# A change to a kernel

A Trainium2 kernel in raw Bass. Each change is traced through the code before it is run; then its result is given, and at the end why.

## The inputs

The reference program's inputs, by name, type and shape:

~~~text
x: float32 [16, 128, 128]
ctx_768: float32 [16, 77, 96]
mask_BxS_bf1: bool [16, 128]
mask_BxS2_bf1: bool [16, 77]
g_xattn: float32 [2]
g_ffn: float32 [2]
L0_xattn_Wq: float32 [128, 128]
L0_xattn_Wk: float32 [96, 128]
L0_xattn_Wv: float32 [96, 128]
L0_xattn_W_film_in: float32 [128, 256]
L0_xattn_b_film_in: float32 [256]
L0_xattn_W_film_out: float32 [128, 256]
L0_xattn_b_film_out: float32 [256]
L0_xattn_g_norm_in: float32 [128]
L0_xattn_b_norm_in: float32 [128]
L0_xattn_g_norm_out: float32 [128]
L0_xattn_b_norm_out: float32 [128]
L0_xattn_g_ffn: float32 [128]
L0_xattn_b_ffn: float32 [128]
L0_xattn_W1: float32 [128, 512]
L0_xattn_b1: float32 [512]
L0_xattn_W2: float32 [512, 128]
L0_xattn_b2: float32 [128]
L0_xattn_log_dt: float32 [128]
L0_xattn_A_re: float32 [128, 64]
L0_xattn_A_im: float32 [128, 64]
L0_xattn_C_re: float32 [128, 64]
L0_xattn_C_im: float32 [128, 64]
L0_xattn_D_skip: float32 [128]
L0_xattn_mod_gate: float32 []
L0_ffn_Wr: float32 [128, 8]
L0_ffn_br: float32 [8]
L0_ffn_W1: float32 [8, 128, 512]
L0_ffn_b1: float32 [8, 512]
L0_ffn_W2: float32 [8, 512, 128]
L0_ffn_b2: float32 [8, 128]
L1_xattn_wq: float32 [128, 128]
L1_xattn_bq: float32 [128]
L1_xattn_wk: float32 [96, 128]
L1_xattn_bk: float32 [128]
L1_xattn_wv: float32 [96, 128]
L1_xattn_bv: float32 [128]
L1_xattn_wo: float32 [128, 128]
L1_xattn_bo: float32 [128]
L1_ffn_Wqkv: float32 [6, 128, 3072]
L1_ffn_q_scale: float32 [6, 64]
L1_ffn_k_scale: float32 [6, 64]
L1_ffn_Wo: float32 [6, 1024, 128]
L1_ffn_ln_g: float32 [6, 128]
L1_ffn_ln_b: float32 [6, 128]
L1_ffn_W1: float32 [6, 128, 682]
L1_ffn_b1: float32 [6, 682]
L1_ffn_W2: float32 [6, 341, 128]
L1_ffn_b2: float32 [6, 128]
~~~

## The kernel

This version passes the check below. Parts that the changes do not touch are left out, as marked.

~~~python
from contextlib import ExitStack
import numpy as np
import concourse.bass as bass
from concourse import mybir
F32 = mybir.dt.float32
I32 = mybir.dt.int32
U8 = mybir.dt.uint8
BF16 = mybir.dt.bfloat16
ALU = mybir.AluOpType
ACT = mybir.ActivationFunctionType
AX = mybir.AxisListType
B = 16
T = 128
D = 128
S2 = 77
DC = 96
EPS = 1e-5
BIG = 1.0e30
GONE = -3.0e38
H0, DH0 = 4, 32
TOPK = 32
HID = 4 * D
NS = 64
NJ, NI = 16, 8
TURN = 6.283185
ROUND = 1.5 * 2.0 ** 23
NE, FE = 8, 512
GB = 4
NG = B // GB
H1, DH1 = 16, 8
SCALE1 = float(1.0 / np.sqrt(DH1))
SPANS = [(0, 5), (5, 5), (10, 6)]
DEPTH = 6
NH = 16
E = 64
WINDOW = 32
INNER = NH * E
FF = int(D * 4 * 2 / 3)
QK_SCALE = 8.0
FC = 3
W_QKV, W_O, W_1, W_2 = 0, 3 * INNER, 3 * INNER + INNER, 3 * INNER + INNER + 2 * FF
W_ALL = W_2 + FC * D
R_G, R_B, R_B1, R_B2, R_QS, R_KS = 0, D, 2 * D, 2 * D + 2 * FF, 3 * D + 2 * FF, 3 * D + 2 * FF + 2 * E
R_ALL = R_KS + 2 * E
def offsets(*sizes):
    at, o = {}, 0
    for name, n in sizes:
        at[name] = (o, n)
        o += n
    return at, o
N_CONST = 11
R0_AT, R0_ALL = offsets(("g_in", D), ("b_in", D), ("g_ffn", D), ("b_ffn", D), ("g_out", D), ("b_out", D), ("b2", D), ("film", 4 * D),
                        ("br", NE), ("bo", D), ("gates", 4), ("mod", 1), ("log_dt", D), ("dskip", D), ("experts", NE))
W0_AT, W0_ALL = offsets(("Wq", 128), ("film", 512), ("W1", HID), ("W2", HID), ("Wr", NE), ("wq1", 128), ("wo1", 128), ("k0", 128), ("v0", 128),
                        ("k1", 128), ("v1", 128), ("Fc", 128), ("Fs", 128), ("Gc", 128), ("Gs", 128), ("are", 128), ("aim", 128), ("cre", 128),
                        ("cim", 128), ("hm0", H0), ("hm1", H1), ("j", NJ), ("i", NI))
C_AT, C_ALL = offsets(("b1", 4), ("bq", 1), ("mb1", 4 * NE), ("m0", 1), ("m1", 1), ("-m0", 1), ("-m1", 1), ("off", 1), ("nz", 1), ("z", 1))
RSQRT_MAGIC = float(0x5F3759DF)
RSQRT_STEPS = 3
RSQRT = ["shift", "guess"] + [f"{s}{i}" for i in range(RSQRT_STEPS) for s in ("square", "half", "newton")]
SETUP = [
    "dta_re", "dta_im", "turns", "cos_turns", "cos_whole", "cos_frac", "sin_turns", "sin_whole", "sin_frac", "e_re", "e_im",
    "e_re_less_1", "c_e_rr", "c_e_ii", "num_re", "c_e_ri", "c_e_ir", "num_im", "a_rr", "a_ii", "a_abs2", "a_inv", "scale", "n_a_rr",
    "n_a_ii", "dc_re_num", "dc_re", "n_a_ir", "n_a_ri", "dc_im_num", "dc_im", "row_cos_0", "row_cos", "row_sin_0", "row_sin",
    "sin_i_turns", "cos_i_turns", "cos_i_whole", "cos_i_frac", "sin_i_whole", "sin_i_frac", "wave_j_turns", "wave_j_off",
    "wave_j_whole", "wave_j_frac", "arg_i", "arg_j", "cos_i_mag", "sin_i_mag", "row_i_cos", "row_i_sin", "row_i", "power_j", "rows",
    "f_cos", "f_sin", "f_half", "f_flip", "text_mask", "context_mask",
]
class Steps:
    def __init__(self, sem, names, lead=1):
        self.sem, self.names, self.lead, self.turn = sem, names, lead, 0
    def start(self):
        return self.lead * len(self.names)
    def at(self, name, n):
        return n * len(self.names) + (self.start() + self.names.index(name) + 1)
    def step(self, name):
        assert self.names[self.turn % len(self.names)] == name, (name, self.names[self.turn % len(self.names)])
        self.turn += 1
        return 1
def pipeline(eng, body, depth, count, base):
    for t in range(depth - 1):
        body([(t - s, base + (t - s)) if s <= t else None for s in range(depth)])
    with eng.Fori(depth - 1, count) as i:
        body([(i - s, i - s + base) if s else (i, i + base) for s in range(depth)])
    for t in range(count, count + depth - 1):
        body([(t - s, base + (t - s)) if t - s < count else None for s in range(depth)])
def rsqrt(dve, S, n, pre, y, h, v):
    yi, vi = y.bitcast(I32), v.bitcast(I32)
    dve.tensor_scalar(yi, vi, 1, None, ALU.logical_shift_right).then_inc(S.sem, S.step(pre + "shift"))
    dve.wait_ge(S.sem, S.at(pre + "shift", n))
    dve.tensor_scalar(yi, yi, -1.0, RSQRT_MAGIC, ALU.mult, ALU.add).then_inc(S.sem, S.step(pre + "guess"))
    last = "guess"
    for i in range(RSQRT_STEPS):
        dve.wait_ge(S.sem, S.at(pre + last, n))
        dve.tensor_tensor(h, y, y, ALU.mult).then_inc(S.sem, S.step(pre + f"square{i}"))
        dve.wait_ge(S.sem, S.at(pre + f"square{i}", n))
        dve.scalar_tensor_tensor(h, h, -0.5, v, ALU.mult, ALU.mult).then_inc(S.sem, S.step(pre + f"half{i}"))
        dve.wait_ge(S.sem, S.at(pre + f"half{i}", n))
        dve.scalar_tensor_tensor(y, h, 1.5, y, ALU.add, ALU.mult).then_inc(S.sem, S.step(pre + f"newton{i}"))
        last = f"newton{i}"
NORM = ["stats", "aggr", "eps"] + RSQRT + ["xn"]
def normalise(dve, S, n, pre, out, x, N, s_pass):
    stats, mv, vv, rr, rh = N[:, 0:6], N[:, 6:8], N[:, 8:9], N[:, 9:10], N[:, 10:11]
    dve.sem_inc(s_pass, 1)
    dve.bn_stats(stats, x).then_inc(S.sem, S.step(pre + "stats"))
    dve.wait_ge(S.sem, S.at(pre + "stats", n))
# ... lines 107 to 114 left out
def flamingo(nc, a, out):
    with ExitStack() as ctx:
        def sb(name, shape, dt=F32):
            return ctx.enter_context(nc.sbuf_tensor(name, shape, dt))
        def sem(name):
            return ctx.enter_context(nc.semaphore(name))
        def steps(name, names, lead=1):
            return Steps(sem(name), names, lead)
        X = sb("X", [T, B, D])
        XD = sb("XD", [T, B, D])
        XS = sb("XS", [T, B, D])
        ident = sb("ident_sb", [128, 128])
        zeros = sb("zeros", [128, 128])
        identb = sb("identb_sb", [128, 128], BF16)
        band = sb("band_sb", [128, 4, 128], BF16)
        rope = sb("rope_sb", [128, 4, E])
        arena = sb("arena", [128, 18 * 1024])
        taken = [0]
        def part(*shape, at=None):
            n = int(np.prod(shape))
            o = taken[0] if at is None else at
            taken[0] = o + n
            assert taken[0] <= 18 * 1024
            ap = arena[:, o:o + n]
            if len(shape) == 2:
                return ap.rearrange("p (a b) -> p a b", a=shape[0])
            if len(shape) == 3:
                return ap.rearrange("p (a b c) -> p a b c", a=shape[0], b=shape[1])
            return ap
        WL = sb("WL", [128, 2, W_ALL])
        RL = sb("RL", [128, 2, R_ALL])
        RT = sb("RT", [128, 2, 4, E])
# ... lines 147 to 164 left out
        on = part(INNER)
# ... lines 166 to 168 left out
        CO = sb("CO", [128, C_ALL])
        CX = sb("CX", [DC + 1, B, S2])
# ... lines 171 to 177 left out
        KF = sb("KF", [128, 3, 128])
        CB = sb("CB", [T, B, NE])
        N1 = sb("N1", [T, 11])
        N2 = sb("N2", [T, 11])
        def w0(name, n=None, k=128):
            o, m = W0_AT[name]
            return W0[0:k, o:o + (n or m)]
        def r0(name):
            o, m = R0_AT[name]
            return R0[:, o:o + m]
        def co(name, i=0):
            o, m = C_AT[name]
            return CO[:, o + i:o + i + 1]
        MW1 = part(NE, FE, at=0)
        MW2 = part(NE, 4, 128, at=4096)
        FO = part(B, 2 * D, at=8192)
        U = part(B, D, at=12288)
# ... lines 195 to 198 left out
        KS = XD[:].rearrange("p b d -> p (b d)")[:, 0:1024].rearrange("p (i d) -> p i d", i=NI)
        KT = sS[:, 15 * 128:16 * 128]
# ... lines 201 to 219 left out
        ACC = XD
        XTA = part(B, T, at=8192)
# ... lines 222 to 232 left out
        pA = ctx.enter_context(nc.psum_tensor("pA", [128, 2, 512], F32))
        pB = ctx.enter_context(nc.psum_tensor("pB", [128, 2, 512], F32))
        pC = ctx.enter_context(nc.psum_tensor("pC", [128, 2, 512], F32))
        pD = ctx.enter_context(nc.psum_tensor("pD", [128, 2, 512], F32))
        def heads(p):
            return p[:].rearrange("p b (h e) -> p (b h) e", e=E)
        def blocks(p):
            return p[:].rearrange("p b (c t) -> p (b c) t", t=128)
        def flat(p):
            return p[:].rearrange("p b n -> p (b n)")
        ld = sem("ld")
        ldc = sem("ldc")
        s_w = [sem("w_even"), sem("w_odd")]
        s_zero = sem("zeroed")
# ... lines 247 to 259 left out
        GT = steps("tables_pool", ["qc", "qs", "kc", "ks"])
        NF = sb("NF", [T, 11])
        xn = sb("xn", [T, D])
        xg = sb("xg", [T, D])
        xb = sb("xb", [T, D])
        xnT = sb("xnT", [D, T])
# ... lines 266 to 305 left out
        V4a = steps("moe_norm_dve", NORM)
        P4b = steps("moe_route_pe", ["xT", "lg"])
        A4b = steps("moe_route_act", ["xT_out"])
        G4b = steps("moe_route_pool", ["keep"])
        V4c = steps("moe_top_dve", ["lb", "max", "idx", "idxf", "gap", "den", "w0", "w1", "c0", "c1", "cb", "keep"])
        A4c = steps("moe_top_act", ["exp"])
        P4d = steps("moe_bias_pe", ["cT", "bb"])
        A4d = steps("moe_bias_act", ["cT_out"])
        V4d = steps("moe_bias_dve", ["acc"])
        pe_experts = [f"h{e}{c}" for c in range(4) for e in [0]]
        for e in range(1, NE + 1):
            pe_experts += ([f"h{e}{c}" for c in range(4)] if e < NE else []) + [f"y{e - 1}"]
        P4e = steps("expert_pe", pe_experts)
        A4e = steps("expert_act", [f"g{e}{c}" for e in range(NE) for c in range(4)])
        V4e = steps("expert_dve", [f"acc{e}" for e in range(NE)])
        V5a = steps("x1_norm_dve", ["x_in"] + NORM)
        P5b = steps("x1_score_pe", ["xT", "q", "k", "S"])
        A5b = steps("x1_score_act", ["xT_out", "q_out", "k_out"])
        G5b = steps("x1_score_pool", ["kbd"])
        V5c = steps("x1_soft_dve", ["max", "sub", "sum", "inv"])
        A5c = steps("x1_soft_act", ["exp"])
        G5d = steps("x1_out_pool", ["cx"])
        P5d = steps("x1_out_pe", ["v", "PT0", "PT1", "O", "oT", "y"])
        A5d = steps("x1_out_act", ["v_out", "pT0", "oT_out"])
        V5d = steps("x1_out_dve", ["pT1", "o_n", "yb", "x_out"])
        V5e = steps("x1_next_dve", NORM)
        G5e = steps("x1_next_pool", ["xs"])
        VF = steps("final_dve", ["x"])
        front = (V1a, P1b, A1b, V1b, A1c, V1c, P1d, A1d, V1d, G1d, P2a, V2a, P2b, A2b, V3a, G3a, P3b, A3b, P3c, V3c, G3c,
                 V3d, V4a, P4b, A4b, G4b, V4c, A4c, P4d, A4d, V4d, P4e, A4e, V4e, V5a, P5b, A5b, G5b, V5c, A5c, G5d, P5d, A5d, V5d, V5e, G5e, VF)
        def after(eng, last, *done):
            for S in done:
                eng.wait_ge(S.sem, S.at(S.names[-1], last))
        q = [sS[:, 128 * i:128 * i + 128] for i in range(15)]
        (dt, dta_re, dta_im, turns, cos, sin, e_re, e_im, mag, num_re, num_im, scale, dc_re, dc_im, spare) = q
        are, aim, cre, cim = w0("are"), w0("aim"), w0("cre"), w0("cim")
        SV = steps("setup_dve", SETUP, lead=0)
        SA = steps("setup_act", ["dt", "gates", "cos", "sin", "mag", "cos_i", "sin_i", "wave_j", "mag_i", "mag_j"], lead=0)
        block = ctx.enter_context(nc.Block())
        def shifted(sp, b):
            return XS[1:T, b, D // 2:D], XD[0:T - 1, b, D // 2:D]
        @block.sync
        def _(sp):
            sp.dma_start(ident[:], a["ident"]).then_inc(ldc, 16)
            sp.dma_start(identb[:], a["identb"]).then_inc(ldc, 16)
            sp.dma_start(band[:], a["band"].rearrange("p (a b) -> p a b", a=4)).then_inc(ldc, 16)
            sp.dma_start(rope[:], a["rope"].rearrange("p (a b) -> p a b", a=4)).then_inc(ldc, 16)
            sp.dma_start(W0[:], a["w0"]).then_inc(ldc, 16)
            sp.dma_start(R0[:], a["r0"].partition_broadcast(128)).then_inc(ldc, 16)
            sp.dma_start(CO[:], a["cols"]).then_inc(ldc, 16)
            sp.dma_start(CX[:], a["ctx"].rearrange("p (b s) -> p b s", b=B)).then_inc(ldc, 16)
            sp.dma_start(b2m[:], a["b2m"]).then_inc(ldc, 16)
            sp.dma_start(tm8[:], a["tmask"]).then_inc(ldc, 16)
            sp.dma_start(vm8[:], a["vmask"]).then_inc(ldc, 16)
            sp.dma_start(X[:], a["x"].rearrange("b t d -> t b d")).then_inc(s_x, 16)
            sp.dma_start(MW1[:], a["mw1"].rearrange("p (e f) -> p e f", e=NE)).then_inc(s_mw, 16)
            sp.dma_start(MW2[:], a["mw2"].rearrange("p (e c d) -> p e c d", e=NE, c=4)).then_inc(s_mw, 16)
            sp.wait_ge(s_ks, 1)
            for i in range(NI):
                sp.dma_start(KT[NJ * i:NJ * i + NJ, :], KS[0:NJ, i, :]).then_inc(s_kt, 16)
            for l in range(2):
                sp.dma_start(WL[:, l, :], a["w_l1"][l]).then_inc(s_w[l], 16)
                sp.dma_start(RL[:, l, :], a["r_l1"][l].partition_broadcast(128)).then_inc(s_w[l], 16)
            def x1(u):
                if u[4]:
                    b, n = u[4]
                    sp.wait_ge(V5e.sem, V5e.at("xn", n))
                    sp.sem_inc(s_pass, 1)
                    sp.wait_ge(s_shx, n * 16 + 16)
                    dst, src = shifted(sp, b)
                    sp.sem_inc(s_pass, 1)
                    sp.dma_start(dst, src).then_inc(s_shx, 16)
            pipeline(sp, x1, 5, B, 0)
            def attn(u):
                if u[1]:
                    b, n = u[1]
                    sp.wait_ge(AV2.sem, AV2.at("x_out", n))
                    sp.sem_inc(s_pass, 1)
                    dst, src = shifted(sp, b)
                    sp.wait_ge(s_sh, n * 16 + 16)
                    sp.sem_inc(s_pass, 1)
                    sp.dma_start(dst, src).then_inc(s_sh, 16)
            def ffn(u):
                if u[3]:
                    b, n = u[3]
                    sp.wait_ge(FV4.sem, FV4.at("x_out", n))
                    sp.sem_inc(s_pass, 1)
                    dst, src = shifted(sp, b)
                    sp.wait_ge(s_shf, n * 16 + 16 * B)
                    sp.sem_inc(s_pass, 1)
                    sp.dma_start(dst, src).then_inc(s_shf, 16)
            def layer(base):
                pipeline(sp, attn, 2, B, base)
                pipeline(sp, ffn, 4, B, base)
# ... lines 400 to 422 left out
        def _(pool):
# ... lines 424 to 434 left out
            pool.wait_ge(s_zero, 4)
            pool.wait_ge(ldc, 16 * N_CONST)
            pool.wait_ge(s_set, 1)
            pool.memset(XS[0:1, :, D // 2:D], 0.0).then_inc(s_clear, 1)
            def x0(u):
                if u[3]:
# ... lines 441 to 448 left out
                    pool.wait_ge(V1d.sem, V1d.at("u", n - 1))
                    mod = r0("mod").to_broadcast([T, 2 * D])
                    pool.tensor_tensor(fm[:], fb[:, 0:2 * D], mod, ALU.mult).then_inc(G1d.sem, G1d.step("fm"))
                    pool.tensor_tensor(FO[:, b, :], fb[:, 2 * D:4 * D], mod, ALU.mult).then_inc(G1d.sem, G1d.step("fo"))
# ... lines 453 to 469 left out
            def route(u):
                if u[1]:
                    b, n = u[1]
                    pool.wait_ge(A4b.sem, A4b.at("xT_out", n))
                    pool.tensor_tensor(XTA[:, b, :], mxT[:], zeros[:], ALU.add).then_inc(G4b.sem, G4b.step("keep"))
            def x1(u):
# ... lines 476 to 483 left out
                if u[1]:
                    b, n = u[1]
                    pool.wait_ge(A5b.sem, A5b.at("k_out", n))
                    pool.wait_ge(P5b.sem, P5b.at("S", n - 1))
                    pool.tensor_tensor(dkb[:], dk[:].unsqueeze(1).to_broadcast([128, H1, S2]), w0("hm1").unsqueeze(2).to_broadcast([128, H1, S2]),
                                       ALU.mult).then_inc(G5b.sem, G5b.step("kbd"))
            pipeline(pool, x0, 4, B, 0)
# ... lines 491 to 501 left out
            def tables(half, lp, n):
                pool.wait_ge(s_w[half], lp * 32 + 32)
                for j, (name, o) in enumerate([("qc", R_QS), ("qs", R_QS + E), ("kc", R_KS), ("ks", R_KS + E)]):
                    pool.tensor_tensor(RT[:, half, j, :], rope[:, j, :], RL[:, half, o:o + E], ALU.mult).then_inc(GT.sem, GT.step(name))
            def attn(half):
                def body(u):
                    if u[0]:
# ... lines 509 to 513 left out
                        for j, (name, qk) in enumerate([("q_c", "q"), ("k_c", "k")]):
                            pool.wait_ge(AV1.sem, AV1.at(f"{qk}_n", n))
                            r3 = rc[:, j, :].rearrange("p (h e) -> p h e", e=E)
                            q3 = qn[:, j, :].rearrange("p (h e) -> p h e", e=E)
                            cs = RT[:, half, 2 * j, :].unsqueeze(1).to_broadcast([T, NH, E])
                            pool.tensor_tensor(r3, q3, cs, ALU.mult).then_inc(AG1.sem, AG1.step(name))
                    if u[1]:
# ... lines 521 to 524 left out
            def ffn(half):
                def body(u):
# ... lines 527 to 530 left out
                    if u[0]:
                        b, n = u[0]
                        pool.wait_ge(FG1.sem, FG1.at("b", n - 1))
                        pool.wait_ge(FV1.sem, FV1.at("xn", n))
                        pool.tensor_tensor(xg[:], xn[:], RL[:, half, R_G:R_G + D], ALU.mult).then_inc(FG1.sem, FG1.step("g"))
                        pool.wait_ge(FG1.sem, FG1.at("g", n))
                        pool.wait_ge(FP2.sem, FP2.at("xT", n - 1))
                        pool.tensor_tensor(xb[:], xg[:], RL[:, half, R_B:R_B + D], ALU.add).then_inc(FG1.sem, FG1.step("b"))
                return body
            with pool.Fori(0, DEPTH // 2) as lp:
# ... lines 541 to 546 left out
        def _(pe):
            pe.wait_ge(s_zero, 4)
            pe.wait_ge(ldc, 16 * N_CONST)
            pe.wait_ge(SV.sem, SV.at("power_j", 0))
            for d in range(128):
# ... lines 552 to 557 left out
            def x0(u):
                if u[3]:
# ... lines 560 to 564 left out
                    pe.wait_ge(A1d.sem, A1d.at("vT_out", n))
                    pe.transpose(pC[0:S2, 0, 128:256], at_, ident[:]).then_inc(P1d.sem, P1d.step("aT"))
                    pe.wait_ge(A1d.sem, A1d.at("vf_out", n - 1))
                    pe.matmul(pC[0:S2, 1, :], avT, w0("film"), start=True, stop=True).then_inc(P1d.sem, P1d.step("vf"))
# ... lines 569 to 571 left out
                if u[1]:
                    b, n = u[1]
                    pe.wait_ge(V1a.sem, V1a.at("xn", n))
                    pe.wait_ge(A1b.sem, A1b.at("xT_out", n - 1))
                    pe.transpose(pA[:, 0, 0:T], ax, ident[:]).then_inc(P1b.sem, P1b.step("xT"))
                    pe.wait_ge(V1b.sem, V1b.at("kbd", n - 1))
                    pe.matmul(pB[:, 0, 0:S2], w0("k0", k=DC), CX[0:DC, b, :], start=True, stop=True).then_inc(P1b.sem, P1b.step("k"))
# ... lines 579 to 582 left out
                    pe.wait_ge(A1c.sem, A1c.at("work", n - 1))
                    pe.matmul(pB[:, 1, 0:H0 * S2], ones[:], vm[:, b, :].unsqueeze(1).to_broadcast([1, H0, S2]), start=True, stop=False)
                    pe.wait_ge(A1b.sem, A1b.at("Q_out", n))
                    pe.wait_ge(V1b.sem, V1b.at("kbd", n))
                    pe.matmul(pB[:, 1, 0:H0 * S2], aqT, akb.rearrange("p h s -> p (h s)"), start=False, stop=True).then_inc(P1b.sem, P1b.step("S"))
# ... lines 588 to 600 left out
            def f0(u):
# ... lines 602 to 608 left out
                if u[1]:
                    b, n = u[1]
                    pe.wait_ge(G3a.sem, G3a.at("b", n))
                    pe.wait_ge(A3b.sem, A3b.at("hT_out", n - 1))
                    pe.transpose(pA[:, 0, 0:T], cy, ident[:]).then_inc(P3b.sem, P3b.step("hT"))
                    pe.wait_ge(A3b.sem, A3b.at("hT_out", n))
                    pe.wait_ge(A3b.sem, A3b.at("gelu", n - 1))
# ... lines 616 to 618 left out
            def route(u):
                if u[3]:
                    b, n = u[3]
                    pe.wait_ge(V4c.sem, V4c.at("cb", n))
                    pe.wait_ge(A4d.sem, A4d.at("cT_out", n - 1))
                    pe.transpose(pC[0:NE, 0, 0:128], c2, ident[:]).then_inc(P4d.sem, P4d.step("cT"))
                    pe.wait_ge(A4d.sem, A4d.at("cT_out", n))
                    pe.wait_ge(V4d.sem, V4d.at("acc", n - 1))
                    pe.matmul(pC[:, 1, 0:D], cT[0:NE, :], b2m[:], start=True, stop=True).then_inc(P4d.sem, P4d.step("bb"))
                if u[1]:
                    b, n = u[1]
                    pe.wait_ge(V4a.sem, V4a.at("xn", n))
                    pe.wait_ge(A4b.sem, A4b.at("xT_out", n - 1))
                    pe.transpose(pA[:, 0, 0:T], ax, ident[:]).then_inc(P4b.sem, P4b.step("xT"))
                    pe.wait_ge(A4b.sem, A4b.at("xT_out", n))
                    pe.wait_ge(V4c.sem, V4c.at("lb", n - 1))
                    pe.matmul(pA[:, 1, 0:NE], mxT, w0("Wr"), start=True, stop=True).then_inc(P4b.sem, P4b.step("lg"))
            def up(g, n, e):
                xt = XTA[:, bass.ts(g, GB), :].rearrange("p b t -> p (b t)")
                for c in range(4):
                    pe.wait_ge(A4e.sem, A4e.at(f"g{(e - 1) % NE}{c}", n - (e == 0)))
                    pe.matmul((pA, pB)[c // 2][:, c % 2, :], MW1[:, e, 128 * c:128 * c + 128], xt, start=True, stop=True).then_inc(P4e.sem, P4e.step(f"h{e}{c}"))
            def down(g, n, e):
                pe.wait_ge(A4e.sem, A4e.at(f"g{e}3", n))
                pe.wait_ge(V4e.sem, V4e.at(f"acc{(e - 2) % NE}", n - (e < 2)))
                for t in range(GB):
                    for c in range(4):
                        ins = pe.matmul(pC[:, e % 2, 128 * t:128 * t + 128], gT[e % 2][:, c, 128 * t:128 * t + 128], MW2[:, e, c, :],
                                        start=(c == 0), stop=(c == 3))
                ins.then_inc(P4e.sem, P4e.step(f"y{e}"))
            def x1(u):
                if u[3]:
# ... lines 651 to 654 left out
                    for g in range(2):
# ... lines 656 to 660 left out
                        for c in range(8):
                            ins = pe.transpose(blocks(pB)[0:S2, c, :], dpr[:, 8 * g + c, :], ident[:])
                        ins.then_inc(P5d.sem, P5d.step(f"PT{g}"))
                    pe.wait_ge(A5d.sem, A5d.at("v_out", n))
# ... lines 665 to 668 left out
                    pe.wait_ge(V5d.sem, V5d.at("o_n", n))
                    pe.transpose(pD[:, 1, 128:256], do_, ident[:]).then_inc(P5d.sem, P5d.step("oT"))
                    pe.wait_ge(A5d.sem, A5d.at("oT_out", n))
                    pe.matmul(pD[:, 1, 256:384], doT, w0("wo1"), start=True, stop=True).then_inc(P5d.sem, P5d.step("y"))
                if u[1]:
                    b, n = u[1]
                    pe.wait_ge(V5a.sem, V5a.at("xn", n))
                    pe.wait_ge(A5b.sem, A5b.at("xT_out", n - 1))
                    pe.transpose(pA[:, 0, 0:T], dx, ident[:]).then_inc(P5b.sem, P5b.step("xT"))
                    pe.wait_ge(A5b.sem, A5b.at("xT_out", n))
                    pe.wait_ge(A5b.sem, A5b.at("k_out", n - 1))
# ... lines 680 to 686 left out
                    ins.then_inc(P5b.sem, P5b.step("S"))
# ... lines 688 to 706 left out
            def attn(half):
                def proj(n, name, p, part, free):
                    for c in range(2):
                        o = W_QKV + part * INNER + 512 * c
                        ins = pe.matmul(p[:, c, :], xsT[:], WL[:, half, o:o + 512], start=True, stop=True)
                    ins.then_inc(AP1.sem, AP1.step(name))
                def scores(n, g, p):
                    for c in range(2):
                        pe.matmul(p[:, c, :], identb[:], band[:].rearrange("p a b -> p (a b)"), start=True, stop=False, skip_group_check=True)
                        for j in range(2):
                            h2 = 4 * g + 2 * c + j
                            ins = pe.matmul(p[:, c, 256 * j:256 * j + 256], qT[:, h2, :],
                                            kbd[:, h2, :, :].rearrange("p a t -> p (a t)"), start=False, stop=(j == 1), skip_group_check=True)
                    ins.then_inc(AP2.sem, AP2.step(f"S{g}"))
                def turn(p, src):
                    for c in range(8):
                        ins = pe.transpose(blocks(p)[:, c, :], src(c), ident[:])
                    return ins
                def body(u):
# ... lines 726 to 731 left out
                    if u[0]:
                        b, n = u[0]
                        pe.wait_ge(AG1.sem, AG1.at("xc", n))
                        pe.wait_ge(AA1.sem, AA1.at("kT_out", n - 1))
                        pe.transpose(pD[:, 0, 0:T], xc[:], ident[:]).then_inc(AP1.sem, AP1.step("xT"))
                        pe.wait_ge(AA1.sem, AA1.at("xsT", n))
                        proj(n, "q", pB, 0, None)
# ... lines 739 to 776 left out
            def ffn(half):
                def body(u):
                    if u[3]:
# ... lines 780 to 782 left out
                        for c in range(FC):
                            ins = pe.transpose(pC[:, 0, 128 * c:128 * c + 128], mg[:, 128 * c:128 * c + 128], ident[:])
                        ins.then_inc(FP4.sem, FP4.step("mT"))
                        pe.wait_ge(FA4.sem, FA4.at("mT_out", n))
# ... lines 787 to 791 left out
                    if u[1]:
                        b, n = u[1]
                        pe.wait_ge(FG1.sem, FG1.at("b", n))
                        pe.wait_ge(FA2.sem, FA2.at("xT_out", n - 1))
                        pe.transpose(pD[:, 0, 0:T], xb[:], ident[:]).then_inc(FP2.sem, FP2.step("xT"))
                        pe.wait_ge(FA2.sem, FA2.at("xT_out", n))
                        pe.wait_ge(FV3.sem, FV3.at("bias", n - 1))
# ... lines 799 to 813 left out
        def _(act):
            def attn(u):
                def head_exp(n, g, p):
                    act.wait_ge(AV2.sem, AV2.at(f"neg{g}", n))
                    if g == 0:
                        act.wait_ge(AP2.sem, AP2.at("PT1", n - 1))
                        act.wait_ge(AV2.sem, AV2.at("rsum", n - 1))
                    for c in range(8):
                        h = 8 * g + c
                        ins = act.activation(prob[:, h, :], blocks(p)[:, c, :], ACT.Exp, bias=nm[:, h:h + 1], scale=QK_SCALE,
                                             accum_out=psums[:, h:h + 1])
                    ins.then_inc(AA2.sem, AA2.step(f"exp{g}"))
# ... lines 826 to 876 left out
            act.wait_ge(s_zero, 4)
            act.wait_ge(ldc, 16 * N_CONST)
            act.activation(dt, r0("log_dt"), ACT.Exp).then_inc(SA.sem, SA.step("dt"))
            act.activation(tg[:], r0("gates"), ACT.Tanh).then_inc(SA.sem, SA.step("gates"))
# ... lines 881 to 910 left out
                    act.wait_ge(P1b.sem, P1b.at("S", n))
# ... lines 912 to 921 left out
                    act.wait_ge(P1b.sem, P1b.at("S", n - 1))
                    act.mul(aqT, pA[:, 1, 0:T], float(1.0 / np.sqrt(DH0))).then_inc(A1b.sem, A1b.step("Q_out"))
            def conv(u):
                if u[1]:
                    c, n = u[1]
                    act.wait_ge(P2b.sem, P2b.at("G", n))
                    act.copy(U[:, bass.ts(c, GB), :].rearrange("p b d -> p (b d)"), pB[:, 0, :]).then_inc(A2b.sem, A2b.step("cv"))
            def f0(u):
                if u[1]:
                    b, n = u[1]
                    act.wait_ge(P3b.sem, P3b.at("hT", n))
                    act.wait_ge(P3b.sem, P3b.at("h", n - 1))
                    act.copy(chT, pA[:, 0, 0:T]).then_inc(A3b.sem, A3b.step("hT_out"))
                    act.wait_ge(P3b.sem, P3b.at("h", n))
                    act.wait_ge(P3c.sem, P3c.at("y", n - 1))
                    for c in range(4):
                        ins = act.activation(cgT[:, c, :], pB[:, 0, 128 * c:128 * c + 128], ACT.Gelu, bias=co("b1", c))
                    ins.then_inc(A3b.sem, A3b.step("gelu"))
# ... lines 940 to 955 left out
            def experts(g, n):
                for e in range(NE):
                    for c in range(4):
                        act.wait_ge(P4e.sem, P4e.at(f"h{e}{c}", n))
                        if c == 0:
                            act.wait_ge(P4e.sem, P4e.at(f"y{(e - 2) % NE}", n - (e < 2)))
                        act.activation(gT[e % 2][:, c, :], (pA, pB)[c // 2][:, c % 2, :], ACT.Gelu, bias=co("mb1", 4 * e + c)).then_inc(A4e.sem, A4e.step(f"g{e}{c}"))
# ... lines 963 to 984 left out
                    act.wait_ge(P5b.sem, P5b.at("S", n - 1))
# ... lines 986 to 1008 left out
        def _(dve):
            def attn(half):
                def rot(n, j, name):
                    q4 = qn[:, j, :].rearrange("p (h two e) -> p h two e", two=2, e=E // 2)
                    s4 = rs[:, j, :].rearrange("p (h two e) -> p h two e", two=2, e=E // 2)
                    for c in range(2):
                        tab = RT[:, half, 2 * j + 1, c * (E // 2):(c + 1) * (E // 2)].unsqueeze(1).to_broadcast([T, NH, E // 2])
                        ins = dve.tensor_tensor(s4[:, :, c, :], q4[:, :, 1 - c, :], tab, ALU.mult)
                    ins.then_inc(AV1.sem, AV1.step(f"{name}_s"))
                    dve.wait_ge(AV1.sem, AV1.at(f"{name}_s", n))
                    dve.wait_ge(AG1.sem, AG1.at(f"{name}_c", n))
                    dve.tensor_tensor(rc[:, j, :], rc[:, j, :], rs[:, j, :], ALU.add).then_inc(AV1.sem, AV1.step(f"{name}_r"))
                def head_max(n, g, p):
                    dve.wait_ge(AP2.sem, AP2.at(f"S{g}", n))
                    dve.tensor_reduce(mx[:, 8 * g:8 * g + 8], blocks(p), AX.X, ALU.max).then_inc(AV2.sem, AV2.step(f"max{g}"))
                    dve.wait_ge(AV2.sem, AV2.at(f"max{g}", n))
                    dve.wait_ge(AA2.sem, AA2.at(f"exp{g}", n - 1))
                    dve.tensor_scalar(nm[:, 8 * g:8 * g + 8], mx[:, 8 * g:8 * g + 8], -QK_SCALE, None, ALU.mult).then_inc(AV2.sem, AV2.step(f"neg{g}"))
                def body(u):
# ... lines 1028 to 1037 left out
                    if u[0]:
# ... lines 1039 to 1046 left out
                        for j, (name, p) in enumerate([("q", pB), ("k", pD)]):
                            q3 = qn[:, j, :].rearrange("p (h e) -> p h e", e=E)
                            dve.tensor_tensor(q3, heads(p), rn[:, j, :].unsqueeze(2).to_broadcast([T, NH, E]), ALU.mult).then_inc(AV1.sem, AV1.step(f"{name}_n"))
                        dve.wait_ge(AV1.sem, AV1.at("k_n", n))
                        rot(n, 0, "q")
                        rot(n, 1, "k")
                    if u[1]:
# ... lines 1054 to 1057 left out
                        dve.reciprocal(rsum[:], psums[:]).then_inc(AV2.sem, AV2.step("rsum"))
                        dve.wait_ge(AV2.sem, AV2.at("rsum", n))
                        dve.wait_ge(AP2.sem, AP2.at("O", n))
                        dve.tensor_tensor(on[:].rearrange("p (h e) -> p h e", e=E), heads(pA), rsum[:].unsqueeze(2).to_broadcast([T, NH, E]), ALU.mult).then_inc(AV2.sem, AV2.step("o_n"))
                        dve.wait_ge(AP2.sem, AP2.at("y", n))
                        dve.tensor_tensor(XD[:, b, :], pA[:, 0, 0:D], XD[:, b, :], ALU.add).then_inc(AV2.sem, AV2.step("x_out"))
                return body
            def ffn(half):
                def body(u):
                    if u[3]:
                        b, n = u[3]
                        dve.wait_ge(FP4.sem, FP4.at("y", n))
                        dve.tensor_tensor(yb[:], pC[:, 1, 0:D], RL[:, half, R_B2:R_B2 + D], ALU.add).then_inc(FV4.sem, FV4.step("yb"))
                        dve.wait_ge(FV4.sem, FV4.at("yb", n))
                        dve.tensor_tensor(XD[:, b, :], yb[:], XD[:, b, :], ALU.add).then_inc(FV4.sem, FV4.step("x_out"))
                    if u[2]:
                        b, n = u[2]
                        dve.wait_ge(FP2.sem, FP2.at("h", n))
                        dve.tensor_tensor(hb[:], pB[:, :, 0:FF], RL[:, half, R_B1:R_B1 + 2 * FF].rearrange("p (a f) -> p a f", a=2), ALU.add).then_inc(FV3.sem, FV3.step("bias"))
                        dve.wait_ge(FA3.sem, FA3.at("gelu", n))
                        dve.wait_ge(FP4.sem, FP4.at("mT", n - 1))
                        dve.tensor_tensor(mg[:, 0:FF], hb[:, 0, :], gg[:], ALU.mult).then_inc(FV3.sem, FV3.step("gated"))
                    if u[0]:
                        b, n = u[0]
                        dve.wait_ge(s_sh, (n + 2) * 16)
                        dve.wait_ge(AG2.sem, AG2.at("xs", n))
                        dve.wait_ge(FG1.sem, FG1.at("g", n - 1))
                        normalise(dve, FV1, n, "", xn[:], XS[:, b, :], NF, s_pass)
                return body
            dve.wait_ge(s_zero, 4)
            def done(name, ins):
                ins.then_inc(SV.sem, SV.step(name))
                dve.wait_ge(SV.sem, SV.at(name, 0))
            def tt(name, out_, x, y, o):
                done(name, dve.tensor_tensor(out_, x, y, o))
            def ts(name, out_, x, s1, s2, o1, o2=None):
                done(name, dve.tensor_scalar(out_, x, s1, s2, o1, o2) if o2 else dve.tensor_scalar(out_, x, s1, s2, o1))
            def over(x, m):
                return x.unsqueeze(2).to_broadcast([128, 128, m])
            def along(x, m):
                return x.unsqueeze(1).to_broadcast([128, 128, m])
            def whole_turns_off(name, x, k):
                ts(name + "_whole", k, x, ROUND, -ROUND, ALU.add, ALU.add)
                tt(name + "_frac", x, x, k, ALU.subtract)
            dve.wait_ge(SA.sem, SA.at("dt", 0))
            tt("dta_re", dta_re, dt, are, ALU.mult)
            tt("dta_im", dta_im, dt, aim, ALU.mult)
            ts("turns", turns, dta_im, float(1 / (2 * np.pi)), None, ALU.mult)
            ts("cos_turns", cos, turns, 0.25, None, ALU.add)
            whole_turns_off("cos", cos, spare)
            ts("sin_turns", sin, turns, 0.0, None, ALU.add)
            whole_turns_off("sin", sin, spare)
            dve.wait_ge(SA.sem, SA.at("mag", 0))
            tt("e_re", e_re, cos, mag, ALU.mult)
            tt("e_im", e_im, sin, mag, ALU.mult)
            ts("e_re_less_1", e_re, e_re, -1.0, None, ALU.add)
            tt("c_e_rr", num_re, cre, e_re, ALU.mult)
            tt("c_e_ii", spare, cim, e_im, ALU.mult)
            tt("num_re", num_re, num_re, spare, ALU.subtract)
            tt("c_e_ri", num_im, cre, e_im, ALU.mult)
            tt("c_e_ir", spare, cim, e_re, ALU.mult)
            tt("num_im", num_im, num_im, spare, ALU.add)
            tt("a_rr", scale, are, are, ALU.mult)
            tt("a_ii", spare, aim, aim, ALU.mult)
            tt("a_abs2", spare, scale, spare, ALU.add)
            done("a_inv", dve.reciprocal(scale, spare))
            ts("scale", scale, scale, 2.0, None, ALU.mult)
            tt("n_a_rr", dc_re, num_re, are, ALU.mult)
            tt("n_a_ii", spare, num_im, aim, ALU.mult)
            tt("dc_re_num", dc_re, dc_re, spare, ALU.add)
            tt("dc_re", dc_re, dc_re, scale, ALU.mult)
            tt("n_a_ir", dc_im, num_im, are, ALU.mult)
            tt("n_a_ri", spare, num_re, aim, ALU.mult)
            tt("dc_im_num", dc_im, dc_im, spare, ALU.subtract)
            tt("dc_im", dc_im, dc_im, scale, ALU.mult)
            ts("row_cos_0", spare, dc_re, co("m0"), None, ALU.mult)
            done("row_cos", dve.scalar_tensor_tensor(num_re, dc_im, co("-m1"), spare, ALU.mult, ALU.add))
            ts("row_sin_0", spare, dc_im, co("-m0"), None, ALU.mult)
            done("row_sin", dve.scalar_tensor_tensor(num_im, dc_re, co("-m1"), spare, ALU.mult, ALU.add))
            tt("sin_i_turns", sQ, over(turns, NI), along(w0("i"), NI), ALU.mult)
            ts("cos_i_turns", sQ2, sQ, 0.25, None, ALU.add)
            whole_turns_off("cos_i", sQ2, sQ3)
            whole_turns_off("sin_i", sQ, sQ3)
            tt("wave_j_turns", sP, over(turns, NJ), along(w0("j"), NJ), ALU.mult)
            ts("wave_j_off", sT1, sP, co("off"), None, ALU.add)
            whole_turns_off("wave_j", sT1, sT2)
            tt("arg_i", sQ3, over(dta_re, NI), along(w0("i"), NI), ALU.mult)
            tt("arg_j", sP, over(dta_re, NJ), along(w0("j"), NJ), ALU.mult)
            dve.wait_ge(SA.sem, SA.at("mag_i", 0))
# ... lines 1147 to 1153 left out
            dve.wait_ge(s_sp, 1)
            done("rows", dve.tensor_copy(KS[0:NJ].rearrange("j i d -> j d i"), pA[0:NJ].rearrange("p b (d i) -> p (b d) i", i=NI)))
            dve.tensor_tensor(KS[0:1, 0, :], KS[0:1, 0, :], r0("dskip")[0:1], ALU.add).then_inc(s_ks, 1)
            dve.wait_ge(s_sp, 2)
            done("f_cos", dve.tensor_copy(KF[:, 0, :], pB[:, 0, 0:128]))
            ts("f_sin", KF[:, 1, :], pB[:, 0, 128:256], co("nz"), None, ALU.mult)
            ts("f_half", KF[:, 2, :], pB[:, 0, 128:256], co("z"), None, ALU.mult)
            done("f_flip", dve.scalar_tensor_tensor(KF[:, 2, :], KF[:, 0, :], co("nz"), KF[:, 2, :], ALU.mult, ALU.add))
            ts("text_mask", tm[:], tm8[:], 1.0 / H0, None, ALU.mult)
            ts("context_mask", vm[:].rearrange("p b s -> p (b s)"), vm8[:], -1.0, BIG, ALU.add, ALU.mult)
            dve.sem_inc(s_set, 1)
            dve.wait_ge(s_x, 16)
            def x0(u):
# ... lines 1167 to 1177 left out
                if u[2]:
# ... lines 1179 to 1192 left out
                    dve.wait_ge(A1c.sem, A1c.at("exp", n - 1))
                    dve.tensor_tensor(esub, pB[:, 1, 0:H0 * S2].rearrange("p (h s) -> p h s", h=H0), m8[:, :, 0:1].to_broadcast([T, H0, S2]),
                                      ALU.subtract).then_inc(V1c.sem, V1c.step("sub"))
                    dve.wait_ge(A1c.sem, A1c.at("exp", n))
# ... lines 1197 to 1201 left out
                    dve.wait_ge(V1c.sem, V1c.at("inv", n))
                    dve.tensor_tensor(ew, ew, tm[:, bass.ds(b, 1)].to_broadcast([T, H0]), ALU.mult).then_inc(V1c.sem, V1c.step("tm"))
                    dve.wait_ge(V1c.sem, V1c.at("tm", n))
                    dve.tensor_tensor(esel, esel, ew.unsqueeze(2).to_broadcast([T, H0, S2]), ALU.mult).then_inc(V1c.sem, V1c.step("wt"))
                    dve.wait_ge(V1c.sem, V1c.at("wt", n))
                    dve.wait_ge(P1d.sem, P1d.at("aT", n - 1))
                    dve.tensor_reduce(at_, esel.rearrange("p h s -> p s h"), AX.X, ALU.add).then_inc(V1c.sem, V1c.step("mean"))
                if u[1]:
                    b, n = u[1]
                    dve.wait_ge(P1b.sem, P1b.at("k", n))
                    dve.wait_ge(P1b.sem, P1b.at("S", n - 1))
                    dve.tensor_tensor(akb, pB[:, 0, 0:S2].unsqueeze(1).to_broadcast([128, H0, S2]), w0("hm0").unsqueeze(2).to_broadcast([128, H0, S2]),
                                      ALU.mult).then_inc(V1b.sem, V1b.step("kbd"))
                if u[0]:
# ... lines 1216 to 1220 left out
            def conv(u):
                if u[0]:
                    c, n = u[0]
                    re, im = pA[:, 0, :].rearrange("p (b d) -> p b d", b=GB), pA[:, 1, :].rearrange("p (b d) -> p b d", b=GB)
                    K = [KF[:, i, :].unsqueeze(1).to_broadcast([128, GB, D]) for i in range(3)]
# ... lines 1226 to 1265 left out
            def route(u):
# ... lines 1267 to 1270 left out
                if u[2]:
                    b, n = u[2]
                    S = V4c
# ... lines 1274 to 1302 left out
            def experts(g, n):
                for e in range(NE):
                    dve.wait_ge(P4e.sem, P4e.at(f"y{e}", n))
                    dve.wait_ge(V4e.sem, V4e.at(f"acc{(e - 1) % NE}", n - (e == 0)))
                    for t in range(GB):
                        b = g * GB + t
                        ins = dve.scalar_tensor_tensor(ACC[:, b, :], pC[:, e % 2, 128 * t:128 * t + 128], CB[:, b, e:e + 1], ACC[:, b, :],
                                                       ALU.mult, ALU.add)
                    ins.then_inc(V4e.sem, V4e.step(f"acc{e}"))
            def x1(u):
# ... lines 1313 to 1316 left out
                if u[3]:
# ... lines 1318 to 1321 left out
                    dve.tensor_tensor(do_.rearrange("p (h e) -> p h e", e=DH1), pD[:, 1, 0:D].rearrange("p (h e) -> p h e", e=DH1),
                                      dinv.unsqueeze(2).to_broadcast([T, H1, DH1]), ALU.mult).then_inc(V5d.sem, V5d.step("o_n"))
                    dve.wait_ge(P5d.sem, P5d.at("y", n))
                    dve.wait_ge(V5d.sem, V5d.at("x_out", n - 1))
# ... lines 1326 to 1328 left out
                if u[2]:
                    b, n = u[2]
                    dve.wait_ge(P5b.sem, P5b.at("S", n))
# ... lines 1332 to 1337 left out
                    for (h, m), p in zip(SPANS, (pC[:, 0, :], pC[:, 1, :], pD[:, 0, :])):
                        ins = dve.tensor_tensor(dsub[:, h:h + m, :], p[:, 0:m * S2].rearrange("p (h s) -> p h s", s=S2),
                                                dmx[:, h:h + m].unsqueeze(2).to_broadcast([T, m, S2]), ALU.subtract)
                    ins.then_inc(V5c.sem, V5c.step("sub"))
                    dve.wait_ge(A5c.sem, A5c.at("exp", n))
# ... lines 1343 to 1346 left out
                if u[0]:
                    b, n = u[0]
                    dve.scalar_tensor_tensor(X[:, b, :], ACC[:, b, :], tg[:, 1:2], X[:, b, :], ALU.mult, ALU.add).then_inc(V5a.sem, V5a.step("x_in"))
                    dve.wait_ge(V5a.sem, V5a.at("x_in", n))
                    dve.wait_ge(P5b.sem, P5b.at("xT", n - 1))
                    normalise(dve, V5a, n, "", dx, X[:, b, :], N1, s_pass)
            pipeline(dve, x0, 4, B, 0)
            pipeline(dve, conv, 2, NG, 0)
            after(dve, NG - 1, A2b)
            pipeline(dve, f0, 4, B, 0)
            after(dve, B - 1, V3d)
            pipeline(dve, route, 4, B, 0)
            after(dve, B - 1, V4d)
            with dve.Fori(0, NG) as g:
                experts(g, g)
            after(dve, NG - 1, V4e)
            pipeline(dve, x1, 5, B, 0)
            after(dve, B - 1, V5e)
            dve.wait_ge(s_clear, 3)
            with dve.Fori(0, DEPTH // 2) as lp:
                for half in range(2):
                    base = lp * (2 * B) + half * B
                    dve.wait_ge(GT.sem, (lp * 2 + (half + 1)) * 4)
                    dve.wait_ge(s_w[half], lp * 32 + 32)
                    pipeline(dve, attn(half), 2, B, base)
                    pipeline(dve, ffn(half), 4, B, base)
            after(dve, B * DEPTH - 1, FV4)
            for g in range(NG):
                at = slice(GB * g, GB * g + GB)
                dve.scalar_tensor_tensor(X[:, at, :], XD[:, at, :], tg[:, 3:4], X[:, at, :], ALU.mult, ALU.add).then_inc(VF.sem, VF.step("x"))
def rope_tables():
    half = np.arange(0, E, 2, dtype=np.float32)
    inv_freq = (1.0 / 10000.0 ** (half / E)).astype(np.float32)
    t = np.arange(T, dtype=np.float32)
    f = t[:, None] * inv_freq[None, :]
    f = np.concatenate([f, f], -1).astype(np.float32)
    base = (half + 0.4 * E) / (1.4 * E)
    power = (t - T // 2) / (WINDOW // 2)
    s = base[None, :] ** power[:, None]
    s = np.concatenate([s, s], -1)
    sign = np.concatenate([-np.ones(E // 2), np.ones(E // 2)])
    c, sn = np.cos(f), np.sin(f) * sign
    return np.stack([c * s, sn * s, c / s, sn / s], 1).reshape(T, 4 * E).astype(np.float32)
def constants():
    import ml_dtypes
    i, j = np.arange(T)[:, None], np.arange(T)[None, :]
    band = np.where((j <= i) & (j >= i - WINDOW), 0.0, -BIG).astype(np.float32)
    return {
        "ident": np.eye(128, dtype=np.float32),
        "identb": np.eye(128).astype(ml_dtypes.bfloat16),
        "band": np.tile(band, (1, 4)).astype(ml_dtypes.bfloat16),
        "rope": rope_tables(),
    }
def layout(inputs):
    w = {k: np.asarray(x) for k, x in inputs.items()}
    wall = np.zeros((DEPTH, 128, W_ALL), np.float32)
    wall[:, :, W_QKV:W_O] = w["L1_ffn_Wqkv"]
    wall[:, :, W_O:W_1] = w["L1_ffn_Wo"].reshape(DEPTH, 8, 128, D).transpose(0, 2, 1, 3).reshape(DEPTH, 128, 8 * D)
    wall[:, :, W_1:W_2] = w["L1_ffn_W1"]
    w2 = np.zeros((DEPTH, FC * 128, D), np.float32)
    w2[:, :FF] = w["L1_ffn_W2"]
    wall[:, :, W_2:] = w2.reshape(DEPTH, FC, 128, D).transpose(0, 2, 1, 3).reshape(DEPTH, 128, FC * D)
    swap = lambda s: np.concatenate([s[:, E // 2:], s[:, :E // 2]], 1)
    qs, ks = w["L1_ffn_q_scale"], w["L1_ffn_k_scale"]
    rall = np.concatenate([w["L1_ffn_ln_g"], w["L1_ffn_ln_b"], w["L1_ffn_b1"], w["L1_ffn_b2"], qs, swap(qs), ks, swap(ks)], 1)
    def rows(x, k=128):
        y = np.zeros((k, x.shape[1]), np.float32)
        y[:x.shape[0]] = x
        return y
    f, t = np.arange(128.0)[:, None], np.arange(128.0)[None, :]
    ang = 2 * np.pi * f * t / 256
    Fc, Fs, Gc, Gs = np.cos(ang).T.copy(), -np.sin(ang).T.copy(), np.cos(ang) / 128, -np.sin(ang) / 128
    sign = (-1.0) ** np.arange(128)
    Fs[:, 0], Gc[0], Gs[0] = sign, 1 / 256, sign / 256
    twice = lambda m: np.concatenate([m.T, m.T], 0)
    hm = lambda h: np.repeat(np.eye(h), 128 // h, 0)
    l0 = lambda k: w["L0_xattn_" + k]
    l1 = lambda k: w["L1_xattn_" + k]
    parts = {
        "Wq": l0("Wq"), "film": np.concatenate([l0("W_film_in"), l0("W_film_out")], 1), "W1": l0("W1"),
        "W2": l0("W2").reshape(4, 128, D).transpose(1, 0, 2).reshape(128, 4 * D), "Wr": w["L0_ffn_Wr"], "wq1": l1("wq"), "wo1": l1("wo"),
        "k0": rows(l0("Wk")), "v0": rows(l0("Wv")), "k1": rows(np.concatenate([l1("wk"), l1("bk")[None]], 0)),
        "v1": rows(np.concatenate([l1("wv"), l1("bv")[None]], 0)), "Fc": Fc, "Fs": Fs, "Gc": Gc, "Gs": Gs,
        "are": twice(l0("A_re")), "aim": twice(l0("A_im")), "cre": twice(l0("C_re")), "cim": twice(l0("C_im")), "hm0": hm(H0), "hm1": hm(H1),
        "j": np.tile(np.arange(NJ), (128, 1)), "i": np.tile(np.arange(NI) * NJ, (128, 1)),
    }
    w0 = np.concatenate([parts[k].astype(np.float32) for k in W0_AT], 1)
    parts = {
        "g_in": l0("g_norm_in"), "b_in": l0("b_norm_in"), "g_ffn": l0("g_ffn"), "b_ffn": l0("b_ffn"), "g_out": l0("g_norm_out"),
        "b_out": l0("b_norm_out"), "b2": l0("b2"), "film": np.concatenate([l0("b_film_in"), l0("b_film_out")]), "br": w["L0_ffn_br"], "bo": l1("bo"),
        "gates": np.stack([w["g_xattn"][0], w["g_ffn"][0], w["g_xattn"][1], w["g_ffn"][1]]), "mod": l0("mod_gate").reshape(1),
        "log_dt": l0("log_dt"), "dskip": l0("D_skip"), "experts": np.arange(NE),
    }
    r0 = np.concatenate([parts[k].astype(np.float32) for k in R0_AT])
    m0 = (np.arange(128) < NS).astype(np.float32)[:, None]
    z = (np.arange(128) == 0).astype(np.float32)[:, None]
    parts = {"b1": l0("b1").reshape(4, 128).T, "bq": l1("bq")[:, None], "mb1": w["L0_ffn_b1"].reshape(4 * NE, 128).T,
             "m0": m0, "m1": 1 - m0, "-m0": -m0, "-m1": m0 - 1, "off": 0.25 * m0, "nz": 1 - z, "z": z}
    cols = np.concatenate([parts[k].astype(np.float32) for k in C_AT], 1)
    ctx = np.ones((DC + 1, B * S2), np.float32)
    ctx[:DC] = w["ctx_768"].transpose(2, 0, 1).reshape(DC, B * S2)
    return {"w_l1": wall, "r_l1": rall, "w0": w0, "r0": r0, "cols": cols, "ctx": ctx, "b2m": w["L0_ffn_b2"],
            "mw1": w["L0_ffn_W1"].transpose(1, 0, 2).reshape(128, NE * FE),
            "mw2": w["L0_ffn_W2"].reshape(NE, 4, 128, D).transpose(2, 0, 1, 3).reshape(128, NE * 4 * D),
            "tmask": w["mask_BxS_bf1"].T.view(np.uint8), "vmask": w["mask_BxS2_bf1"].reshape(1, B * S2).view(np.uint8),
            "x": w["x"]}
def kernel(**inputs):
    import concourse.bacc as _bacc
    from concourse.bass_utils import run_bass_kernel_spmd
    arrays = dict(constants(), **layout(inputs))
    arrays = {name: np.ascontiguousarray(x) for name, x in arrays.items()}
    nc = _bacc.Bacc("TRN2", target_bir_lowering=False, num_devices=1)
    a = {name: nc.dram_tensor(name, x.shape, mybir.dt.from_np(x.dtype), kind="ExternalInput").ap() for name, x in arrays.items()}
    out = nc.dram_tensor("out", (B, T, D), F32, kind="ExternalOutput").ap()
    flamingo(nc, a, out)
    r = run_bass_kernel_spmd(nc, [arrays], core_ids=[0])
    return r.results[0]["out"]
~~~

## The check

Each version is built for the chip and then run in the instruction-level simulator with its race detector on. The run must end, and the outputs must be finite and agree with the reference within bounds. A version can fail by a data race, a semaphore race, a deadlock, NaN or inf, wrong values, a read of memory that it has not written, or a refusal by the build. The simulator fills memory that was never written with NaN and refuses most reads of bytes that still belong to an earlier tile.

## Change 1, to the kernel above

~~~diff
--- before.py
+++ after.py
@@ -16,6 +16,7 @@
 DC = 96
 EPS = 1e-5
 BIG = 1.0e30
+BIG16 = -(2.0 ** 100)
 GONE = -3.0e38
 H0, DH0 = 4, 32
 TOPK = 32
@@ -48,7 +49,7 @@
         at[name] = (o, n)
         o += n
     return at, o
-N_CONST = 11
+N_CONST = 10
 R0_AT, R0_ALL = offsets(("g_in", D), ("b_in", D), ("g_ffn", D), ("b_ffn", D), ("g_out", D), ("b_out", D), ("b2", D), ("film", 4 * D),
                         ("br", NE), ("bo", D), ("gates", 4), ("mod", 1), ("log_dt", D), ("dskip", D), ("experts", NE))
 W0_AT, W0_ALL = offsets(("Wq", 128), ("film", 512), ("W1", HID), ("W2", HID), ("Wr", NE), ("wq1", 128), ("wo1", 128), ("k0", 128), ("v0", 128),
@@ -59,6 +60,7 @@
 RSQRT_STEPS = 3
 RSQRT = ["shift", "guess"] + [f"{s}{i}" for i in range(RSQRT_STEPS) for s in ("square", "half", "newton")]
 SETUP = [
+    "identb", "band",
     "dta_re", "dta_im", "turns", "cos_turns", "cos_whole", "cos_frac", "sin_turns", "sin_whole", "sin_frac", "e_re", "e_im",
     "e_re_less_1", "c_e_rr", "c_e_ii", "num_re", "c_e_ri", "c_e_ir", "num_im", "a_rr", "a_ii", "a_abs2", "a_inv", "scale", "n_a_rr",
     "n_a_ii", "dc_re_num", "dc_re", "n_a_ir", "n_a_ri", "dc_im_num", "dc_im", "row_cos_0", "row_cos", "row_sin_0", "row_sin",
@@ -347,8 +349,7 @@
         @block.sync
         def _(sp):
             sp.dma_start(ident[:], a["ident"]).then_inc(ldc, 16)
-            sp.dma_start(identb[:], a["identb"]).then_inc(ldc, 16)
-            sp.dma_start(band[:], a["band"].rearrange("p (a b) -> p a b", a=4)).then_inc(ldc, 16)
+            sp.dma_start(xg[:], a["band"]).then_inc(ldc, 16)
             sp.dma_start(rope[:], a["rope"].rearrange("p (a b) -> p a b", a=4)).then_inc(ldc, 16)
             sp.dma_start(W0[:], a["w0"]).then_inc(ldc, 16)
             sp.dma_start(R0[:], a["r0"].partition_broadcast(128)).then_inc(ldc, 16)
@@ -1099,6 +1100,9 @@
             def whole_turns_off(name, x, k):
                 ts(name + "_whole", k, x, ROUND, -ROUND, ALU.add, ALU.add)
                 tt(name + "_frac", x, x, k, ALU.subtract)
+            dve.wait_ge(ldc, 16 * N_CONST)
+            done("identb", dve.tensor_copy(identb[:], ident[:]))
+            done("band", dve.tensor_copy(band[:], xg[:].unsqueeze(1).to_broadcast([128, 4, 128])))
             dve.wait_ge(SA.sem, SA.at("dt", 0))
             tt("dta_re", dta_re, dt, are, ALU.mult)
             tt("dta_im", dta_im, dt, aim, ALU.mult)
@@ -1388,13 +1392,11 @@
     c, sn = np.cos(f), np.sin(f) * sign
     return np.stack([c * s, sn * s, c / s, sn / s], 1).reshape(T, 4 * E).astype(np.float32)
 def constants():
-    import ml_dtypes
     i, j = np.arange(T)[:, None], np.arange(T)[None, :]
-    band = np.where((j <= i) & (j >= i - WINDOW), 0.0, -BIG).astype(np.float32)
+    band = np.where((j <= i) & (j >= i - WINDOW), 0.0, BIG16).astype(np.float32)
     return {
         "ident": np.eye(128, dtype=np.float32),
-        "identb": np.eye(128).astype(ml_dtypes.bfloat16),
-        "band": np.tile(band, (1, 4)).astype(ml_dtypes.bfloat16),
+        "band": band,
         "rope": rope_tables(),
     }
 def layout(inputs):
~~~

### Trace

1. The diff, in its order.
 - `BIG16 = -(2.0 ** 100)`: a new negative host constant.
 - `N_CONST = 10` instead of 11: the count behind every printed `ldc` wait.
 - `SETUP` gains `"identb", "band"` at its head: names of the semaphore in `SV` (`lead=0`).
 - SP queue: the loads of `identb` and of the four-block bf16 `band` go; `xg[:]` <- `a["band"]` comes, on `ldc`.
 - DVE setup: a wait on `ldc`, then two `tensor_copy` instructions, `ident` -> `identb` and `xg` -> `band` (blocks broadcast).
 - `constants()`: `identb` is dropped, `band` becomes one fp32 [128, 128] array with `BIG16`, and the `ml_dtypes` import goes.

2. Does `N_CONST` match the loads? After the change, the increments of `ldc` are: `ident` 16, `xg` 32, `rope` 48, `W0` 64, `R0` 80, `CO` 96, `CX` 112, `b2m` 128, `tm8` 144, `vm8` 160. The threshold is 16 * 10 = 160. It equals the total, so no partial completion of one DMA can stand in for another: the Trainium skill's DMA page says a semaphore shared by DMAs in flight is only meaningful once all increments are in, and here 160 requires all ten. `X` counts on `s_x`, `MW1` and `MW2` on `s_mw`. The old 176 appears in no printed wait.

3. Shapes and dtypes of the load. `xg = sb("xg", [T, D])` has T = D = 128 and default F32, 512 bytes per partition. `a["band"]` is `np.where(...).astype(np.float32)`, [128, 128], turned to F32 by `from_np`. Source and destination agree and no cast occurs, so the SP queue is allowed. The name exists before the block: it is allocated near `NF` and `xn`, while the DMA is traced later.

4. The step names. `SV = steps("setup_dve", SETUP, lead=0)`, so `start()` is 0. `at("identb", 0)` = 1 and `at("band", 0)` = 2; `dta_re` moves from 1 to 3. `done` calls `S.step(name)` with an assertion on order: turn 0 expects `identb`, turn 1 `band`, turn 2 `dta_re`. The diff issues exactly that order. Each `done` then waits for its own count. Printed readers use names, such as `SV.at("power_j", 0)`, hence they shift by 2 with the increments.

5. Is the new DVE wait able to block? Before it stands `dve.wait_ge(s_zero, 4)`, already there. The ten constant loads come first on SP, ahead of `sp.wait_ge(s_ks, 1)`, the first printed SP wait. Nothing in those loads depends on DVE. ACT reaches `dt` from `s_zero` and `ldc` alone in the printed lines. DVE proceeds at 160, writes two tiles, then waits for `dt`. There is no cycle.

6. Are the copies legal? First: SBUF fp32 [128, 128] to SBUF bf16 [128, 128] on VectorE, a cast copy. Second: output [128, 4, 128] bf16, input `xg[:].unsqueeze(1).to_broadcast([128, 4, 128])`, that is steps 0 and 1 within a partition. Both have 512 output elements for the second and 128 for the first; dim 0 is the partition in all operands. Neither touches PSUM and neither accumulates, so no low-precision reduction is involved. Source and destination are separate tensors, so a two-port mode cannot overwrite its own source.

7. Who reads `identb` and `band`, and under which order? The printed reader is `scores` in PE: `pe.matmul(p[:, c, :], identb[:], band[:].rearrange(...), start=True, ...)`. Formerly the `ldc` wait ordered this; now that wait says nothing about the two tiles. PE, however, next executes `pe.wait_ge(SV.sem, SV.at("power_j", 0))` before its transposes. `power_j` lies far behind `band` in `SETUP`, and DVE waited on count 2 before issuing `dta_re`, so reaching `power_j` implies that both copies completed. The RAW is closed for every layer, first or last. No later writer of either tile is printed.

8. Does `xg` still belong to someone else while it carries the band? Its printed writer is Pool in `ffn`: `pool.tensor_tensor(xg[:], xn[:], ...)`. Pool passes `pool.wait_ge(s_set, 1)` before any phase, and DVE issues `dve.sem_inc(s_set, 1)` only after the `context_mask` completion wait. A sequencer increment alone would not prove engine completion, but here the `done` wait on `band` stands ahead of it. The WAR is closed. The first writer of `xg` is the DMA, complete at 160 before DVE reads. Pool lines before `s_set` and the initial memsets behind `s_zero` are partly left out; the printed lines name no early use of `xg`, and it is a standalone tensor, so setup scratch in `sS` does not overlap it.

9. Could Pool's later read of `xg` get the mask? In `ffn`, `xb` is formed after `FG1.at("g", n)`, which follows a full [128, 128] overwrite. For n = 0, a middle n, and n = 95 the same wait applies. No stale mask survives.

10. Values. The identity's 0 and 1 are exact in bf16. -(2^100) is a power of two, about -1.27e30, exact and in range. Identity times band adds 0 or -1.27e30 into fp32 PSUM. The matmul pair stays bf16 with bf16 and start=True is unchanged.

11. Does the softmax survive? Row i allows columns max(0, i - 32) to i. Row 0 keeps column 0, row 64 keeps 32 to 64, row 127 keeps 95 to 127; each row has a finite maximum. The exponent is 8 * (-1.27e30) + `nm`, about -1.0e31, far from the fp32 limit of 3.4e38, and exp gives 0. The old broadcast of four host copies by `np.tile(band, (1, 4))` puts the same 128 columns into each block, as the step-0 dimension does. The `BIG` used for `vm` is untouched.

12. Leftovers. `a["identb"]` is no longer read in the printed lines; `ml_dtypes` had its only printed uses in the removed entries. SBUF does not grow, because `xg` already existed.

13. Weighing. No fault has been found in counts, order, legality or values. The riskiest new access is PE's read of `band` written by DVE rather than by DMA; PE's `wait_ge` on `SV.at("power_j", 0)` closes it. The reuse of `xg` is the second, closed by `s_set`, with a small remainder in the unprinted early lines. The forecast is a pass.

Verdict before the run: it passes the check (chance of passing: 93 in 100).

### Result

The version passed the check.

## Why change 1 passed

A near version failed with a data race:

~~~text
RaceCondition: Single-core race (core 0)
READ(ident_sb) without proper synchronization with prior op WRITE(ident_sb) that updates ldc to 16, but this READ only waited on ldc >= 0. The prior op is SDMA packets on HWDGE queue of SP (qSPDynamicHW) engines 0,1,2,3,4,5,6,7,8,9,10,11,12,13,14,15 (#0 on engine 0).
Prior Instruction I-52 :  SP DMACopy out=[dt.float32@ident_sb_set:[[128, 128], [1, 128]]] in=[dt.float32@ident_set:[[128, 128], [1, 128]]] queue=qSPDynamicHW mode=Copy oob_is_err=True cce_op=AluOpType.bypass single_packet=False ant_dge_precooked=True  update:S[ldc]+=16
[cut]
~~~

From that version to this one:

~~~diff
--- before.py
+++ after.py
@@ -1101,4 +1101,5 @@
                 ts(name + "_whole", k, x, ROUND, -ROUND, ALU.add, ALU.add)
                 tt(name + "_frac", x, x, k, ALU.subtract)
+            dve.wait_ge(ldc, 16 * N_CONST)
             done("identb", dve.tensor_copy(identb[:], ident[:]))
             done("band", dve.tensor_copy(band[:], xg[:].unsqueeze(1).to_broadcast([128, 4, 128])))
~~~

The easiest place to break is the pair of copies at the head of the DVE setup, `dve.tensor_copy(identb[:], ident[:])` and the one from `xg[:]`. Both read what SP's DMAs write. Before them DVE has only `dve.wait_ge(s_zero, 4)`, which covers no constant load in the printed lines.

The older setup work starts after `dve.wait_ge(SA.sem, SA.at("dt", 0))`. ACT issues `dt` after its own `act.wait_ge(ldc, 16 * N_CONST)`, so DVE got the loads through ACT. The new copies stand ahead of that wait and need their own.

`dve.wait_ge(ldc, 16 * N_CONST)` supplies it: ten loads of 16 make 160, which is the whole total, so every load has landed. The near version lacks just this line. Its message names a read of `ident_sb` that "only waited on ldc >= 0", against the SP DMACopy I-52. The reader's instruction is cut off; it is likely the `identb` copy. The `xg` copy was equally unordered with its load, but the message does not name it.

The rule comes from the code and the message, and the Trainium skill's DMA page agrees: data is known to have landed once the full increment has arrived. The simulator's pass settles nothing about the chip, where this version was not run.

The trace in hindsight. The forecast was right. Step 2 decided it, with 160 as the sum of all ten loads, together with step 8's "complete at 160 before DVE reads". The weighing in step 13 looked elsewhere: it named PE's read of `band` as the riskiest access, while the near run broke at the read of `ident_sb`. Step 5 put the copies ahead of the wait for `dt`, and `dt` behind ACT's wait on `ldc`, but only to rule out a deadlock; no step said that the older setup had been ordered behind the loads through `dt`. Step 8 rested partly on left-out early lines for other users of `xg`; the pass shows no race there in the simulator.

To carry over. When a change puts a read of DMA-loaded data ahead of the wait that indirectly ordered an engine behind the loads, check that before that read the engine waits for the full total of the load semaphore, itself or through another engine that has waited for it.
